# A change to a kernel

A Trainium2 kernel in raw Bass. Each change is traced through the code before it is run; then its result is given, and at the end why.

## The inputs

From the reference program:

~~~python
kernel_name = 'mk_sandwich_d1_jaxref_r4_703b8e'
_drawn_inputs = setup_inputs
def setup_inputs(seed: int=0):
    np.random.seed(seed)
    _w = jnp.asarray
    def _L0_attn_setup():
        import jax, jax.numpy as jnp
        import numpy as np
        B, L, D_MODEL, D_STATE = (8, 1024, 256, 64)
        key = jax.random.key(seed)
        k1, k2, k3, k4 = jax.random.split(key, 4)
        u = jax.random.normal(k1, (B, L, D_MODEL), dtype=jnp.float32)
        A_log = jnp.log(jnp.arange(1, D_STATE + 1, dtype=jnp.float32))
        D = jax.random.normal(k2, (D_MODEL,), dtype=jnp.float32)
        C_re = jax.random.normal(k3, (D_MODEL, D_STATE), dtype=jnp.float32)
        C_im = jax.random.normal(k4, (D_MODEL, D_STATE), dtype=jnp.float32)
        log_dt = jnp.log(jnp.full((D_MODEL,), 0.01, dtype=jnp.float32))
        return {'u': u, 'A_log': A_log, 'D': D, 'C_re': C_re, 'C_im': C_im, 'log_dt': log_dt}
    _L0_attn_in = _L0_attn_setup()
    def _L0_ffn_setup():
        import jax, jax.numpy as jnp
        import numpy as np
        E = 8
        K = 2
        DIM = 256
        DFF = 512
        def _moe(x, Wg, bg, w1, w2):
            B, S, D = x.shape
            t = x.reshape(-1, D)
            logits = t @ Wg.T + bg
            probs = jax.nn.softmax(logits, axis=-1)
            topw, topi = jax.lax.top_k(probs, K)
            topw = topw / jnp.sum(topw, axis=-1, keepdims=True)
            combine = jnp.sum(jax.nn.one_hot(topi, E, dtype=t.dtype) * topw[..., None], axis=1)
            def body(acc, packed):
                w1e, w2e, ce = packed
                h = t @ w1e.T
                gate, up = jnp.split(h, 2, axis=-1)
                a = jax.nn.silu(gate) * up
                o = a @ w2e.T
                return (acc + ce[:, None] * o, None)
            out, _ = jax.lax.scan(body, jnp.zeros_like(t), (w1, w2, combine.T))
            return out.reshape(B, S, D)
        key = jax.random.key(seed)
        ks = jax.random.split(key, 5)
        B, S = (4, 512)
        x = jax.random.normal(ks[0], (B, S, DIM), dtype=jnp.float32)
        Wg = jax.random.normal(ks[1], (E, DIM), dtype=jnp.float32) * 0.02
        bg = jax.random.normal(ks[2], (E,), dtype=jnp.float32) * 0.02
        w1 = jax.random.normal(ks[3], (E, DFF, DIM), dtype=jnp.float32) * 0.02
        w2 = jax.random.normal(ks[4], (E, DIM, DFF // 2), dtype=jnp.float32) * 0.02
        return {'x': x, 'Wg': Wg, 'bg': bg, 'w1': w1, 'w2': w2}
    _L0_ffn_in = _L0_ffn_setup()
    _d = {'L0_attn_u': _L0_attn_in['u'], 'L0_attn_A_log': _L0_attn_in['A_log'], 'L0_attn_D': _L0_attn_in['D'], 'L0_attn_C_re': _L0_attn_in['C_re'], 'L0_attn_C_im': _L0_attn_in['C_im'], 'L0_attn_log_dt': _L0_attn_in['log_dt'], 'L0_ffn_Wg': _L0_ffn_in['Wg'], 'L0_ffn_bg': _L0_ffn_in['bg'], 'L0_ffn_w1': _L0_ffn_in['w1'], 'L0_ffn_w2': _L0_ffn_in['w2']}
    _x0 = _d['L0_attn_u']
    _d['L0_attn_u'] = jax.random.normal(jax.random.fold_in(jax.random.key(seed), 1), (8, 2048, 256), dtype=_x0.dtype)
    del _x0
    return _d
def setup_inputs(seed=0):
    import zlib
    import numpy as np
    out = dict(_drawn_inputs(seed))
    spreads = {'L0_attn_log_dt': (-4.605170249938965, 0.2)}
    factors = {}
    for name, (base, spread) in spreads.items():
        noise = np.random.default_rng([zlib.crc32(name.encode()), seed]).standard_normal(out[name].shape)
        drawn = base * np.exp(spread * noise) if base else spread * noise
        out[name] = jnp.asarray(drawn.astype(out[name].dtype))
    for name, factor in factors.items():
        out[name] = (out[name] * factor).astype(out[name].dtype)
    return out
~~~

## The kernel

This version passes the check below. Parts that the changes do not touch are left out, as marked.

~~~python
from contextlib import ExitStack
import numpy as np
import concourse.bass as bass
from concourse import mybir
F32 = mybir.dt.float32
I32 = mybir.dt.int32
ALU = mybir.AluOpType
ACT = mybir.ActivationFunctionType
AX = mybir.AxisListType
PE, SP = mybir.EngineType.PE, mybir.EngineType.SP
P = 128
B, L, C = 8, 2048, 256
NS = 64
E, K2 = 8, 2
DFF = 512
HF = DFF // 2
CH = L // P
NT = B * CH
KC = C // P
GB = 4
NG = NT // GB
PARTS = 4
GP = NG // PARTS
TP = NT // PARTS
CAPT = TP + 1
CAPR = CAPT * P
MT = TP * K2 + E
MP = MT // 2
SG = 8
NSG = C // SG
PR = SG // 2
NQ = 16
EPS = 1e-5
class Steps:
    def __init__(self, engine, sem, per, at, done=0):
        self.engine, self.sem, self.per, self.at, self.done = engine, sem, per, at, done
    def __call__(self, instruction):
        instruction.then_inc(self.sem, 1)
        self.done += 1
    def wait(self):
        self.engine.wait_ge(self.sem, self.at * self.per + self.done)
    def end(self):
        assert self.done == self.per, (self.done, self.per)
def ssm_moe_block(nc, u, A_log, D, C_re, log_dt, Wg, bg, w1, w2, out):
    ctx = ExitStack()
    with ctx:
        def sem(name):
            return ctx.enter_context(nc.semaphore(name))
        def sems(name, n=2):
            return [sem(f"{name}{i}") for i in range(n)]
        def region(name, words, dt=F32):
            return ctx.enter_context(nc.sbuf_tensor(name, [P, words], dt))
        class Carve:
            def __init__(self, base, size):
                self.base, self.size, self.at = base, size, 0
            def take(self, *shape):
                n = int(np.prod(shape))
                v = self.base[:, self.at:self.at + n]
                self.at += n
                assert self.at <= self.size, (self.at, self.size)
                names = " ".join(f"d{i}" for i in range(len(shape)))
                if len(shape) == 1:
                    return v
                return v.rearrange(f"p ({names}) -> p {names}", **{f"d{i}": s for i, s in enumerate(shape)})
            def two(self, *shape):
                return [self.take(*shape), self.take(*shape)]
        def scratch(name, shape):
            return nc.dram_tensor(name, shape, F32, kind="Internal").ap()
# ... lines 69 to 77 left out
        PSZ = C * TP
        hid = region("hid", PARTS * PSZ)
        H = hid[:, :].rearrange("p (q c t) -> p q c t", q=PARTS, c=C)
# ... lines 81 to 86 left out
        before = small.take(P)
        ones = small.take(P)
# ... lines 89 to 103 left out
        chosen, seen = [small.two(E * GB) for _ in range(2)]
# ... lines 105 to 125 left out
        zero_row = tabs.take(C)
        tile_no = tabs.take(MT)
        steps_k = tabs.take(TP)
# ... lines 129 to 173 left out
        banks = ctx.enter_context(nc.psum_tensor("banks", [P, 8 * 512], F32))
        def bank(i, n=1):
            return banks[:, 512 * i:512 * (i + n)]
# ... lines 177 to 190 left out
        rp = [bank(7)[:, 2 * GB * E + 2 * E * i:2 * GB * E + 2 * E * i + 2 * E] for i in range(2)]
        passed = sem("passed")
        const_in, const_ready, exp_ready, table_ready, ct_psum = (
            sem("const_in"), sem("const_ready"), sem("exp_ready"), sem("table_ready"), sem("ct_psum"))
        a_loaded, a_dve, a_scale, a_done = sems("a_loaded", 4), sems("a_dve", 4), sems("a_scale", 4), sems("a_done", 4)
        k_arg, k_exp, k_mm = sems("k_arg"), sems("k_exp"), sems("k_mm")
        k_row, k_tr, k_ready, t_stored = sem("k_row"), sem("k_tr"), sem("k_ready"), sem("t_stored")
        w_loaded, w_psum, w_copied, w_stored = sem("w_loaded"), sem("w_psum"), sem("w_copied"), sem("w_stored")
        s_toep, s_arg, s_exp, s_coef = sems("s_toep"), sems("s_arg"), sems("s_exp"), sems("s_coef")
        s_in, s_state, s_out, s_copied = sems("s_in"), sems("s_state"), sems("s_out"), sems("s_copied")
        weights_in, tabs_ready = sem("weights_in"), sem("tabs_ready")
        b_x, b_saved, b_pre, b_rstd, b_y = sems("b_x"), sems("b_saved"), sems("b_pre"), sems("b_rstd"), sems("b_y")
        b_dve, b_eg = sems("b_dve"), sems("b_eg")
        b_tp, b_tT, b_lt, b_rank, b_sent = sems("b_tp"), sems("b_tT"), sems("b_lt"), sem("b_rank"), sems("b_sent")
        q_dve, q_padded = sem("q_dve"), sem("q_padded")
        m_in, m_xp, m_xT, m_h, m_gate, m_a = (
            sems("m_in"), sems("m_xp"), sems("m_xT"), sems("m_h"), sems("m_gate"), sems("m_a"))
        m_ap, m_aT, m_o, m_oc, m_out = sems("m_ap"), sems("m_aT"), sems("m_o"), sems("m_oc"), sems("m_out")
        f_x, f_idx, f_got, f_dve, f_scale, f_z, f_saved = (
            sems("f_x"), sems("f_idx"), sems("f_got"), sems("f_dve"), sems("f_scale"), sems("f_z"), sems("f_saved"))
        def apart(engine):
            engine.sem_inc(passed, 1)
        CONSTS = 20
        TABLES = 6
        K_STEPS = 3
        A_DVE = 11
        B_PRE = 25
        B_DVE = 31
        Q_DVE = 22
        F_DVE = 20
        B_VAR1, B_BIAS, B_SUM = 10, 11, 15
        B_ROWS, B_LG, B_GAP, B_SEEN, B_IDX = 4, 5, 13, 19, 28
        F_SUM, F_VAR, F_BIAS = 8, 18, 19
        ROUNDS = NG // 4
        K_ROUNDS = ROUNDS // 2
        K_HALF = K_ROUNDS // 2
        GU = GP // 2
        MU = MP // 2
        SENT = 16 * K2 * GB
        CY = 8
        NCY = GP // 2
        def after(engine, sem_, value):
            if not (isinstance(value, int) and value == 0):
                engine.wait_ge(sem_, value)
        def loop(engine, count, body):
            body(0)
            with engine.Fori(0, count - 1) as i:
                body(i + 1)
        def cycles(engine, cycle, m, b, f):
            first = m == 0 or b == 0 or f == 0
            if first:
                cycle(0, m, b, f, False)
            with engine.Fori(0, NCY - 1 - first) as i:
                cycle(i + 1 if first else i, m, b, f, False)
            cycle(NCY - 1, m, b, f, True)
        def following(i, b, last):
            return (b, i + 1) if not last else (b + 1, 0) if b + 1 < PARTS else None
        class Pair:
            def __init__(self, p, i, c):
                self.p, self.s, self.u, self.j = p, c % 2, MU * p + CY // 2 * i + c // 2, CY * i + c
        block = ctx.enter_context(nc.Block())
        @block.sync
        def _(sp):
# ... lines 254 to 262 left out
            def w_load(n):
                after(sp, w_psum, n)
                for v, w in ((wrow1, w1), (wrow2, w2)):
                    sp.dma_start(v, w.rearrange("e (j p) k -> p e j k", p=P)[:, bass.ds(n, 1)].rearrange("p o j k -> p (o j) k")).then_inc(w_loaded, 16)
            def w_store(n):
                sp.wait_ge(w_copied, 2 * n + 2)
                for v, w in ((wst1, w1_dram), (wst2, w2_dram)):
                    sp.dma_start(w[:, :, bass.ds(n, 1), :].rearrange("p k o n -> p k (o n)"), v).then_inc(w_stored, 16)
            def a_round(n, first=False, last=False):
                for s in range(4):
                    after(sp, a_done[s], n)
                    sp.dma_start(slots[:, s], u_rows[:, bass.ds(4 * GB * n + GB * s, GB), :]).then_inc(a_loaded[s], 16)
                if not first:
                    w_store(n - 1)
                if not last:
                    w_load(n + 1)
# ... lines 279 to 283 left out
            w_store(ROUNDS - 1)
            def b_load(n, s):
                after(sp, b_saved[s], 16 * n)
                if not isinstance(n, int):
                    apart(sp)
                after(sp, b_dve[s], B_DVE * (n - 1) + B_ROWS if not isinstance(n, int) or n else 0)
                sp.dma_start(slots[:, s], u_rows[:, bass.ds(2 * GB * n + GB * s, GB), :]).then_inc(b_x[s], 16)
            def b_save(n, s):
                sp.wait_ge(b_pre[s], B_PRE * n + B_SUM)
                sp.dma_start(x2_rows[:, bass.ds(2 * GB * n + GB * s, GB), :], slots[:, s]).then_inc(b_saved[s], 16)
# ... lines 294 to 308 left out
            def m_load(pair, tiles):
                after(sp, m_xp[pair.s], pair.u)
                if not isinstance(pair.u, int):
                    apart(sp)
                lists = list_dram[pair.p].rearrange("(n r) c -> n r c", r=P)
                for t, at in enumerate(tiles):
                    sp.dma_start(xin[pair.s][:, t, :], lists[bass.ds(at, 1)].rearrange("o r c -> r (o c)")).then_inc(m_in[pair.s], 16)
            def two_pairs(p, i, c):
                v = nc.values_load_multi_w_load_instructions(in_tile[0:1, p, bass.ds(2 * CY * i + 2 * c, 4)], engines=(SP,),
                                                             min_val=0, max_val=E * CAPT - 1)[1]
                return {c: v[0:2], c + 1: v[2:4]}
            def m_first(p):
                sp.wait_ge(q_dve, Q_DVE * p + 2)
                sp.wait_ge(tabs_ready, 3)
                for e in range(0, E, 4):
                    ends_at = nc.values_load_multi_w_load_instructions(idx_pad[0:1, e:e + 4], engines=(SP,), min_val=0, max_val=E * CAPR - P)[1]
                    for at in ends_at:
                        sp.dma_start(list_dram[p][bass.ds(at, P), :], zero_row).then_inc(q_padded, 16)
                sp.wait_ge(q_dve, Q_DVE * (p + 1))
                sp.wait_ge(q_padded, 16 * E * (p + 1))
                for s in range(2):
                    sp.wait_ge(b_sent[s], SENT * GU * (p + 1))
                tiles = two_pairs(p, 0, 0)
                tiles.update(two_pairs(p, 0, 2))
                for c in range(4):
                    m_load(Pair(p, 0, c), tiles[c])
            def f_store(n, s):
                sp.wait_ge(f_dve[s], F_DVE * (n + 1))
                sp.dma_start(out_rows[:, bass.ds(2 * GB * n + GB * s, GB), :], fx[s]).then_inc(f_saved[s], 16)
            def f_load(n, s):
                after(sp, f_saved[s], 16 * n)
                if not isinstance(n, int):
                    apart(sp)
                sp.wait_ge(b_saved[s], 16 * (n + 1))
                sp.dma_start(fx[s], x2_rows[:, bass.ds(2 * GB * n + GB * s, GB), :]).then_inc(f_x[s], 16)
            def cycle(i, m, b, f, last):
                tiles = {}
                ahead = b is not None and following(i, b, last) is not None
                for k in range(CY):
                    if m is not None:
                        if k % 2 == 0:
                            tiles.update(two_pairs(m, i, k + 4))
                        m_load(Pair(m, i, k + 4), tiles[k + 4])
                    if ahead and k == 1:
                        for s in range(2):
                            b_load(GU * b + i + 1, s)
                    if f is not None and k == 2 and not (f == 0 and isinstance(i, int) and i == 0):
                        f_store(GU * f + i - 1, 1)
                    if f is not None and k == 3:
                        for s in range(2):
                            f_load(GU * f + i, s)
                    if ahead and k in (5, 6):
                        b_save(GU * b + i + 1, k - 5)
                    if f is not None and k == 7:
                        f_store(GU * f + i, 0)
# ... lines 364 to 374 left out
        def _(pool):
# ... lines 376 to 391 left out
            def exponents(g, s, sem_):
                pool.tensor_tensor(arg[s], wd[:, bass.ds(PR * g, PR)].unsqueeze(2).broadcast_to([P, PR, P + 1]),
                                   iota_l.unsqueeze(1).broadcast_to([P, PR, P + 1]), ALU.mult).then_inc(sem_, 1)
            def power(of, sem_):
                pool.tensor_tensor(of[2], of[0], minus_half, ALU.pow).then_inc(sem_, 1)
            def a_round(n, with_k):
                for s in range(4):
                    if with_k:
                        for d in range(2):
                            after(pool, k_exp[d], 4 * n + s)
                            exponents(8 * n + 2 * s + d, d, k_arg[d])
                    pool.wait_ge(a_dve[s], A_DVE * n + A_DVE - 1)
                    power(norm4[s], a_scale[s])
# ... lines 405 to 412 left out
            def s_exponents(n):
                for s in range(2):
                    after(pool, s_exp[s], 2 * n)
                    pool.tensor_tensor(
                        vrow[s], dt_row[:, bass.ds(2 * SG * n + SG * s, SG)].rearrange("p (q m) -> p q m", m=2).unsqueeze(3).broadcast_to([P, PR, 2, NS]),
                        a_row.unsqueeze(1).unsqueeze(1).broadcast_to([P, PR, 2, NS]), ALU.mult).then_inc(s_arg[s], 1)
                    exponents(2 * n + s, s, s_arg[s])
            loop(pool, NSG // 2, s_exponents)
            def send(n, s):
                pool.wait_ge(b_dve[s], B_DVE * n + B_IDX)
                if not isinstance(n, int):
                    apart(pool)
                for k in range(K2):
                    for t in range(GB):
                        pool.indirect_dma_start(list_dram[send.part], bass.IndirectOffsetOnAxis(idx[s][:, k, t:t + 1], 0),
                                                slots[:, 2 + s, t, :], None).then_inc(b_sent[s], 16)
            def gather(n, s):
                after(pool, f_dve[s], F_DVE * n)
                pool.wait_ge(f_idx[s], n + 1)
                if not isinstance(n, int):
                    apart(pool)
                for k in range(K2):
                    for t in range(GB):
                        pool.indirect_dma_start(gat[s][:, k, t, :], None, eo_dram[gather.part],
                                                bass.IndirectOffsetOnAxis(idx_f[s][:, k, t:t + 1], 0)).then_inc(f_got[s], 16)
            def y_power(n, s):
                pool.wait_ge(b_pre[s], B_PRE * n + B_VAR1)
                power(norm4[s], b_rstd[s])
            def x_power(n, s):
                pool.wait_ge(b_pre[s], B_PRE * n + B_PRE)
                power(norm8[s], b_rstd[s])
            def share_power(n, s):
                pool.wait_ge(b_dve[s], B_DVE * n + B_GAP)
                pool.tensor_tensor(eg[s], e_base, gap[s], ALU.pow).then_inc(b_eg[s], 1)
            def o_power(n, s):
                pool.wait_ge(f_dve[s], F_DVE * n + F_VAR)
                power(norm4[2 + s], f_scale[s])
            def cycle(i, m, b, f, last):
                ahead = b is not None and following(i, b, last) is not None
                if b is not None:
                    nb, send.part = GU * b + i, b
                    for s in range(2):
                        if ahead:
                            y_power(nb + 1, s)
                        share_power(nb, s)
                if f is not None:
                    nf, gather.part = GU * f + i, f
                    o_power(nf, 0)
                if b is not None:
                    for s in range(2):
                        send(nb, s)
                        if ahead:
                            x_power(nb + 1, s)
                if f is not None:
                    o_power(nf, 1)
                    if not last:
                        for s in range(2):
                            gather(nf + 1, s)
            def first_gather(f):
                for s in range(2):
                    pool.wait_ge(m_out[s], 16 * MU * (f + 1))
                gather.part = f
                for s in range(2):
                    gather(GU * f, s)
            for s in range(2):
                y_power(0, s)
            for s in range(2):
                x_power(0, s)
            cycles(pool, cycle, None, 0, None)
            pool.memset(zero_row, 0.0).then_inc(tabs_ready, 1)
            pool.iota(tile_no, [[1, MT]], base=0, channel_multiplier=0, allow_small_or_imprecise_dtypes=True).then_inc(tabs_ready, 1)
            pool.iota(steps_k, [[P, TP]], base=0, channel_multiplier=0, allow_small_or_imprecise_dtypes=True).then_inc(tabs_ready, 1)
            for p in range(PARTS):
                if p == 1:
                    pool.wait_ge(q_dve, Q_DVE * 2)
                if p:
                    first_gather(p - 1)
                cycles(pool, cycle, p, p + 1 if p + 1 < PARTS else None, p - 1 if p else None)
            first_gather(PARTS - 1)
            cycles(pool, cycle, None, None, PARTS - 1)
        @block.scalar
        def _(act):
# ... lines 495 to 499 left out
            def store_blocks(q):
                h, first = divmod(C // NQ * q, P)
                act.wait_ge(k_ready, K_STEPS * (h + 1))
                v = k_pad[first:first + C // NQ, h, P - 1:2 * P - 1]
                skew = bass.AP(v.tensor, v.offset, [v.ap[0], [-1, P], [1, P]])
                act.dma_start(toep_dram[C // NQ * q:C // NQ * q + C // NQ], skew).then_inc(t_stored, 16)
# ... lines 506 to 525 left out
            def s_powers(n, s):
                act.wait_ge(s_arg[s], 2 * n + 1)
                after(act, s_in[s], n)
                act.activation(e1[s].rearrange("p q (h n) -> p q h n", h=3)[:, :, 0:3:2, :], vrow[s], ACT.Exp,
                               scale=rev_pos).then_inc(s_exp[s], 1)
                act.wait_ge(s_arg[s], 2 * n + 2)
                after(act, s_coef[s], 2 * n)
                act.activation(e2[s], arg[s], ACT.Exp, scale=-1.0).then_inc(s_exp[s], 1)
            def s_copy(n, s):
                act.wait_ge(s_out[s], n + 1)
                for m in range(2):
                    last = act.activation(
                        H[:, :, bass.ds(2 * SG * n + SG * s, SG), :].rearrange("p q (c m) t -> p m c q t", m=2)[:, m],
                        yp[s][:, m].rearrange("p c (q t) -> p c q t", q=PARTS), ACT.Copy)
                last.then_inc(s_copied[s], 1)
            s_powers(0, 0)
            s_powers(0, 1)
            def s_step(n):
                for s in range(2):
                    s_powers(n + 1, s)
                    s_copy(n, s)
# ... lines 547 to 549 left out
            for s in range(2):
                act.wait_ge(s_copied[s], NSG // 2)
            def b_apply(n, s):
                act.wait_ge(b_x[s], 16 * (n + 1))
                act.wait_ge(b_pre[s], B_PRE * n + B_BIAS)
                for t in range(GB):
                    last = act.activation(slots[:, s, t, :], slots[:, s, t, :], ACT.Identity, bias=norm4[s][3][:, t:t + 1])
                last.then_inc(b_y[s], 1)
            def b_copy(n, s):
                after(act, b_lt[1 - s], n + s)
                for h in range(2):
                    act.wait_ge(b_tp[s], 2 * n + h + 1)
                    act.activation(tTs[h], tp[h], ACT.Copy).then_inc(b_tT[s], 1)
            def m_xcopy(pair):
                act.wait_ge(m_xp[pair.s], pair.u + 1)
                after(act, m_h[pair.s], pair.u)
                act.activation(xT[pair.s], px, ACT.Copy).then_inc(m_xT[pair.s], 1)
            def m_silu(pair):
                act.wait_ge(m_h[pair.s], pair.u + 1)
                after(act, m_a[pair.s], pair.u)
                act.activation(gate[pair.s], ph[pair.s][:, :, 0:HF], ACT.Silu).then_inc(m_gate[pair.s], 1)
            def m_ocopy(pair):
                act.wait_ge(m_o[pair.s], pair.u + 1)
                after(act, m_out[pair.s], 16 * pair.u)
                act.activation(o_b[pair.s], po, ACT.Copy).then_inc(m_oc[pair.s], 1)
                act.wait_ge(m_oc[pair.s], pair.u + 1)
                eouts = eo_dram[pair.p].rearrange("(j t r) c -> r j t c", t=2, r=P)
                act.dma_start(eouts[:, bass.ds(pair.j, 1)].rearrange("r o t c -> r (o t) c"), o_b[pair.s]).then_inc(m_out[pair.s], 16)
            def f_apply(n, s):
                act.wait_ge(f_dve[s], F_DVE * n + F_BIAS)
                for t in range(GB):
                    last = act.activation(gat[s][:, 1, t, :], gat[s][:, 0, t, :], ACT.Identity,
                                          scale=norm4[2 + s][2][:, t:t + 1], bias=norm4[2 + s][3][:, t:t + 1])
                last.then_inc(f_z[s], 1)
            def cycle(i, m, b, f, last):
                ahead = b is not None and following(i, b, last) is not None
                for k in range(CY):
                    if m is not None:
                        m_silu(Pair(m, i, k + 2))
                        m_xcopy(Pair(m, i, k + 4))
                        m_ocopy(Pair(m, i, k))
                    if b is not None and k in (0, 1):
                        b_copy(GU * b + i, k)
                    if ahead and k in (2, 3):
                        b_apply(GU * b + i + 1, k - 2)
                    if f is not None and k in (5, 7):
                        f_apply(GU * f + i, (k - 5) // 2)
            for s in range(2):
                b_apply(0, s)
# ... lines 599 to 622 left out
        def _(dve):
            def moments(st, tiles, s, w, of):
                for t in range(GB):
                    st(dve.bn_stats(stats[w][s][:, t, :], tiles(t)))
# ... lines 627 to 647 left out
            st.end()
            def bias(st, of):
                st(dve.tensor_tensor(of[3], of[1], of[2], ALU.mult))
            def a_round(n):
                def a_moments(s):
                    dve.wait_ge(a_loaded[s], 16 * (n + 1))
                    moments(Steps(dve, a_dve[s], A_DVE, n), lambda t: slots[:, s, t, :], s % 2, s // 2, norm4[s])
                def a_bias(s):
                    st = Steps(dve, a_dve[s], A_DVE, n, A_DVE - 1)
                    dve.wait_ge(a_scale[s], n + 1)
                    st.wait()
                    bias(st, norm4[s])
                    st.end()
# ... lines 661 to 709 left out
            def bt(v):
                return v.unsqueeze(2).broadcast_to([P, GB, E])
            def be(v):
                return v.unsqueeze(1).broadcast_to([P, GB, E])
            def scan_out(p, i, s, t):
                return H[:, p, :, bass.ds(2 * GB * i + GB * s + t, 1)].rearrange("p c o -> p (c o)")
            def b_moments(p, i, s):
                n = GU * p + i
                after(dve, b_y[s], n)
                if not isinstance(n, int):
                    apart(dve)
                st = Steps(dve, b_pre[s], B_PRE, n)
                moments(st, lambda t: scan_out(p, i, s, t), s, 0, norm4[s])
                assert st.done == B_VAR1
            def b_bias(n, s):
                st = Steps(dve, b_pre[s], B_PRE, n, B_VAR1)
                dve.wait_ge(b_rstd[s], 2 * n + 1)
                st.wait()
                bias(st, norm4[s])
                assert st.done == B_BIAS
            def b_sum(p, i, s):
                n = GU * p + i
                st = Steps(dve, b_pre[s], B_PRE, n, B_BIAS)
                x = slots[:, s]
                dve.wait_ge(b_y[s], n + 1)
                if not isinstance(n, int):
                    apart(dve)
                for t in range(GB):
                    st(dve.scalar_tensor_tensor(x[:, t, :], scan_out(p, i, s, t), norm4[s][2][:, t:t + 1], x[:, t, :], ALU.mult, ALU.add))
                assert st.done == B_SUM
                st.wait()
                moments(st, lambda t: x[:, t, :], s, 1, norm8[s])
                st.end()
            def b_rows(n, s):
                st = Steps(dve, b_dve[s], B_DVE, n)
                x, rows = slots[:, s], slots[:, 2 + s]
                after(dve, b_sent[s], SENT * n)
                dve.wait_ge(b_rstd[s], 2 * n + 2)
                dve.wait_ge(b_pre[s], B_PRE * (n + 1))
                for t in range(GB):
                    st(dve.tensor_scalar(rows[:, t, :], x[:, t, :], norm8[s][1][:, t:t + 1], norm8[s][2][:, t:t + 1], ALU.add, ALU.mult))
                assert st.done == B_ROWS
            def b_choose(n, s):
                st = Steps(dve, b_dve[s], B_DVE, n, B_ROWS)
                dve.wait_ge(b_lt[s], n + 1)
                st(dve.tensor_tensor(lg[s], lp[s], be(bg_row), ALU.add))
                st.wait()
                st(dve.tensor_reduce(best[s], lg[s], AX.X, ALU.max))
                st.wait()
                st(dve.tensor_tensor(tmp[s], lg[s], bt(best[s]), ALU.is_equal))
                st.wait()
                st(dve.tensor_tensor(tmp2[s], tmp[s], be(rev_e), ALU.mult))
                st.wait()
                st(dve.tensor_reduce(pick[s], tmp2[s], AX.X, ALU.max))
                st.wait()
                st(dve.tensor_tensor(oh1[s], be(rev_e), bt(pick[s]), ALU.is_equal))
                st.wait()
                st(dve.scalar_tensor_tensor(lg2[s], oh1[s], -1e30, lg[s], ALU.mult, ALU.add))
                st.wait()
                st(dve.tensor_reduce(best2[s], lg2[s], AX.X, ALU.max))
                st.wait()
                st(dve.tensor_tensor(gap[s], best2[s], best[s], ALU.subtract))
                assert st.done == B_GAP
                st(dve.tensor_tensor(tmp[s], lg2[s], bt(best2[s]), ALU.is_equal))
                st.wait()
                st(dve.tensor_tensor(tmp2[s], tmp[s], be(rev_e), ALU.mult))
                st.wait()
                st(dve.tensor_reduce(pick[s], tmp2[s], AX.X, ALU.max))
                st.wait()
                st(dve.tensor_tensor(oh2[s], be(rev_e), bt(pick[s]), ALU.is_equal))
                st.wait()
                by_tile = chosen[s].rearrange("p (e t) -> p t e", e=E)
                st(dve.tensor_tensor(by_tile, oh1[s], oh2[s], ALU.add))
                st.wait()
                st(dve.tensor_tensor_scan(seen[s], scan_keep, chosen[s], 0.0, ALU.mult, ALU.add))
                assert st.done == B_SEEN
            def b_places(n, s):
                st = Steps(dve, b_dve[s], B_DVE, n, B_SEEN)
                by_tile = chosen[s].rearrange("p (e t) -> p t e", e=E)
                at = 2 * GB * n + GB * s
                st.wait()
                st(dve.tensor_tensor(pos[s], seen[s].rearrange("p (e t) -> p t e", e=E), by_tile, ALU.subtract))
                dve.wait_ge(b_rank, n + 1)
                st(dve.tensor_tensor(rank_base[s], rp[s][:, 0:E], run, ALU.add))
                st.wait()
                st(dve.tensor_tensor(pos[s], pos[s], be(rank_base[s]), ALU.add))
                st(dve.tensor_tensor(run, rp[s][:, E:2 * E], run, ALU.add))
                st.wait()
                st(dve.tensor_tensor(tmp[s], oh1[s], pos[s], ALU.mult))
                st(dve.tensor_tensor(tmp2[s], oh2[s], pos[s], ALU.mult))
                st.wait()
                st(dve.tensor_reduce(slot_tab[:, 0, bass.ds(at, GB)], tmp[s], AX.X, ALU.add))
                st(dve.tensor_reduce(slot_tab[:, 1, bass.ds(at, GB)], tmp2[s], AX.X, ALU.add))
                st.wait()
                after(dve, b_sent[s], SENT * n)
                st(dve.tensor_scalar(idx[s], slot_tab[:, :, bass.ds(at, GB)], 0.0, None, ALU.add))
                assert st.done == B_IDX
            def b_shares(n, s):
                st = Steps(dve, b_dve[s], B_DVE, n, B_IDX)
                at = 2 * GB * n + GB * s
                dve.wait_ge(b_eg[s], n + 1)
                st(dve.tensor_scalar(wsum[s], eg[s], 1.0, None, ALU.add))
                st.wait()
                st(dve.reciprocal(w_tab[:, 0, bass.ds(at, GB)], wsum[s]))
                st.wait()
                st(dve.tensor_tensor(w_tab[:, 1, bass.ds(at, GB)], w_tab[:, 0, bass.ds(at, GB)], eg[s], ALU.mult))
                st.end()
                st.wait()
# ... lines 818 to 862 left out
            def m_mul(pair):
                dve.wait_ge(m_gate[pair.s], pair.u + 1)
                after(dve, m_ap[pair.s], pair.u)
                dve.tensor_tensor(act_b[pair.s], gate[pair.s], ph[pair.s][:, :, HF:DFF], ALU.mult).then_inc(m_a[pair.s], 1)
            def m_acopy(pair):
                dve.wait_ge(m_ap[pair.s], pair.u + 1)
                after(dve, m_o[pair.s], pair.u)
                dve.tensor_copy(aT[pair.s], pa).then_inc(m_aT[pair.s], 1)
            def f_places(n, s):
                after(dve, f_got[s], SENT * n)
                if not isinstance(n, int):
                    apart(dve)
                dve.tensor_copy(idx_f[s], slot_tab_i[:, :, bass.ds(2 * GB * n + GB * s, GB)]).then_inc(f_idx[s], 1)
            def f_sum(n, s):
                st = Steps(dve, f_dve[s], F_DVE, n)
                at = 2 * GB * n + GB * s
                dve.wait_ge(f_got[s], SENT * (n + 1))
                for t in range(GB):
                    st(dve.tensor_scalar(gat[s][:, 0, t, :], gat[s][:, 0, t, :], w_tab[:, 0, bass.ds(at + t, 1)], None, ALU.mult))
                st.wait()
                for t in range(GB):
                    st(dve.scalar_tensor_tensor(gat[s][:, 0, t, :], gat[s][:, 1, t, :], w_tab[:, 1, bass.ds(at + t, 1)],
                                                gat[s][:, 0, t, :], ALU.mult, ALU.add))
                assert st.done == F_SUM
            def f_moments(n, s):
                st = Steps(dve, f_dve[s], F_DVE, n, F_SUM)
                st.wait()
                moments(st, lambda t: gat[s][:, 0, t, :], s, 2, norm4[2 + s])
                assert st.done == F_VAR
            def f_bias(n, s):
                st = Steps(dve, f_dve[s], F_DVE, n, F_VAR)
                dve.wait_ge(f_scale[s], n + 1)
                st.wait()
                bias(st, norm4[2 + s])
                assert st.done == F_BIAS
            def f_add(n, s):
                st = Steps(dve, f_dve[s], F_DVE, n, F_BIAS)
                dve.wait_ge(f_x[s], 16 * (n + 1))
                dve.wait_ge(f_z[s], n + 1)
                st(dve.tensor_tensor(fx[s], fx[s], gat[s][:, 1], ALU.add))
                st.end()
            def cycle(i, m, b, f, last):
                nb = GU * b + i if b is not None else None
                nf = GU * f + i if f is not None else None
                to = following(i, b, last) if b is not None else None
                for k in range(CY):
                    if f is not None and k == 7:
                        f_bias(nf, 1)
                    if m is not None:
                        m_acopy(Pair(m, i, k + 1))
                        m_mul(Pair(m, i, k + 2))
                    if b is not None:
                        if k == 0:
                            b_rows(nb, 0)
                            b_rows(nb, 1)
                        elif k in (1, 2):
                            b_choose(nb, k - 1)
                        elif k == 3:
                            b_places(nb, 0)
                            b_places(nb, 1)
                        elif k == 4:
                            b_shares(nb, 0)
                            b_shares(nb, 1)
                    if to:
                        if k in (0, 1):
                            b_moments(*to, k)
                        elif k in (2, 3):
                            b_bias(nb + 1, k - 2)
                        elif k in (4, 5):
                            b_sum(*to, k - 4)
                    if f is not None:
                        if k == 2:
                            f_sum(nf, 0)
                        elif k == 3:
                            f_moments(nf, 0)
                        elif k == 4:
                            f_bias(nf, 0)
                        elif k == 5:
                            f_sum(nf, 1)
                            if not last:
                                f_places(nf + 1, 0)
                                f_places(nf + 1, 1)
                        elif k == 6:
                            f_moments(nf, 1)
                            f_add(nf, 0)
                        elif k == 7:
                            f_add(nf, 1)
# ... lines 950 to 957 left out
            cycles(dve, cycle, None, 0, None)
            dve.wait_ge(tabs_ready, 3)
            tile_table(0)
            for p in range(PARTS):
# ... lines 962 to 983 left out
        def _(pe):
# ... lines 985 to 990 left out
            def w_transpose(n):
                pe.wait_ge(w_loaded, 32 * (n + 1))
                after(pe, w_copied, 2 * n)
                for k in range(KC):
                    for j in range(DFF // P):
                        pe.transpose(wp1[:, k, P * j:P * j + P], wrow1[:, j, P * k:P * k + P], ident)
                    for j in range(C // P):
                        last = pe.transpose(wp2[:, k, P * j:P * j + P], wrow2[:, j, P * k:P * k + P], ident)
                last.then_inc(w_psum, 1)
# ... lines 1000 to 1021 left out
            def channel(m):
                return H[:, :, bass.ds(m, 1), :].rearrange("p q o t -> p q (o t)")
            def s_inputs(n, s):
                pe.wait_ge(s_exp[s], 2 * n + 1)
                after(pe, s_state[s], n)
                for q in range(PR):
                    for m in range(2):
                        last = pe.matmul(xp[s][:, q, :].rearrange("p (q t) -> p q t", q=PARTS), e1[s][:, q, NS * m:NS * m + P],
                                         channel(2 * SG * n + SG * s + 2 * q + m), start=(m == 0), stop=(m == 1))
                last.then_inc(s_in[s], 1)
# ... lines 1032 to 1046 left out
            def s_step(n):
                s_inputs(n, 1)
                s_outputs(n, 0)
                s_inputs(n + 1, 0)
                s_outputs(n, 1)
# ... lines 1052 to 1055 left out
            for s in range(2):
                pe.wait_ge(s_copied[s], NSG // 2)
            def b_transpose(n, s, over):
                pe.wait_ge(b_dve[s], B_DVE * n + B_ROWS)
                for h in range(2):
                    if over is None:
                        after(pe, b_tT[1 - s], 2 * (n + s))
                    else:
                        pe.wait_ge((m_xT, m_aT)[h][over[h].s], over[h].u + 1)
                    for t in range(2):
                        for k in range(KC):
                            last = pe.transpose(tp[h][:, t, k, :], slots[:, 2 + s, 2 * h + t, P * k:P * k + P], ident)
                    last.then_inc(b_tp[s], 1)
            def b_logits(n, s):
                if s == 0:
                    after(pe, b_dve[1], B_DVE * n)
                else:
                    pe.wait_ge(b_dve[0], B_DVE * n + B_LG)
                for t in range(GB):
                    if t % 2 == 0:
                        pe.wait_ge(b_tT[s], 2 * n + t // 2 + 1)
                    for k in range(KC):
                        last = pe.matmul(lp[s][:, t, :], tTs[t // 2][:, t % 2, k, :], wgT[:, k, :], start=(k == 0), stop=(k == KC - 1))
                last.then_inc(b_lt[s], 1)
            def b_ranks(n):
                for s in range(2):
                    pe.wait_ge(b_dve[s], B_DVE * n + B_SEEN)
                for s in range(2):
                    for v, w in ((before, 0), (ones, 1)):
                        last = pe.matmul(rp[s][:, E * w:E * w + E], v, seen[s].rearrange("p (e t) -> p e t", e=E)[:, :, GB - 1],
                                         start=True, stop=True)
                last.then_inc(b_rank, 1)
            def two_pairs(p, i, c):
                v = nc.values_load_multi_w_load_instructions(tile_e[0:1, p, bass.ds(2 * CY * i + 2 * c, 4)], engines=(PE,),
                                                             min_val=0, max_val=E - 1)[1]
                return {c: v[0:2], c + 1: v[2:4]}
            def m_xtr(pair):
                pe.wait_ge(m_in[pair.s], 32 * (pair.u + 1))
                after(pe, m_xT[1 - pair.s], pair.u + pair.s)
                for t in range(2):
                    for k in range(KC):
                        last = pe.transpose(px[:, t, k, :], xin[pair.s][:, t, P * k:P * k + P], ident)
                last.then_inc(m_xp[pair.s], 1)
            def m_up(pair, experts):
                pe.wait_ge(m_xT[pair.s], pair.u + 1)
                after(pe, m_a[pair.s], pair.u)
                for t, e in enumerate(experts):
                    for k in range(KC):
                        last = pe.matmul(ph[pair.s][:, t, :], xT[pair.s][:, t, k, :], W1[:, k, bass.ds(e, 1), :].rearrange("p o n -> p (o n)"),
                                         start=(k == 0), stop=(k == KC - 1))
                last.then_inc(m_h[pair.s], 1)
            def m_atr(pair):
                pe.wait_ge(m_a[pair.s], pair.u + 1)
                after(pe, m_aT[1 - pair.s], pair.u + pair.s)
                for t in range(2):
                    for k in range(KC):
                        last = pe.transpose(pa[:, t, k, :], act_b[pair.s][:, t, P * k:P * k + P], ident)
                last.then_inc(m_ap[pair.s], 1)
            def m_down(pair, experts):
                pe.wait_ge(m_aT[pair.s], pair.u + 1)
                after(pe, m_oc[1 - pair.s], pair.u + pair.s)
                for t, e in enumerate(experts):
                    for k in range(KC):
                        last = pe.matmul(po[:, t, :], aT[pair.s][:, t, k, :], W2[:, k, bass.ds(e, 1), :].rearrange("p o n -> p (o n)"),
                                         start=(k == 0), stop=(k == KC - 1))
                last.then_inc(m_o[pair.s], 1)
            def cycle(i, m, b, f, last):
                nb = GU * b + i if b is not None else None
                of = {}
                for k in range(CY):
                    if m is not None:
                        if k == 0:
                            of.update(two_pairs(m, i, 0))
                        if k % 2 == 0:
                            of.update(two_pairs(m, i, k + 2))
                        m_up(Pair(m, i, k + 2), of[k + 2])
                        if b is not None and k in (1, 2):
                            pe.wait_ge(b_tT[k - 1], 2 * nb + 2)
                        m_atr(Pair(m, i, k + 1))
                    if b is not None and k in (1, 2):
                        b_logits(nb, k - 1)
                    if m is not None:
                        m_xtr(Pair(m, i, k + 4))
                        m_down(Pair(m, i, k), of[k])
                    if b is not None and k in (0, 1):
                        b_transpose(nb, k, None if m is None else (Pair(m, i, k + 4), Pair(m, i, k + 1)))
                    if b is not None and k == 2:
                        b_ranks(nb)
            cycles(pe, cycle, None, 0, None)
            pe.wait_ge(weights_in, 32)
            pe.wait_ge(b_tT[1], 2 * GU)
            for p in range(PARTS):
                pairs = [Pair(p, 0, c) for c in range(MP)]
                if p == 0:
# ... lines 1150 to 1174 left out
_INS = ["L0_attn_u", "L0_attn_A_log", "L0_attn_D", "L0_attn_C_re", "L0_attn_log_dt",
        "L0_ffn_Wg", "L0_ffn_bg", "L0_ffn_w1", "L0_ffn_w2"]
_OUTS = [((B, L, C), "float32")]
def kernel(**inputs):
# ... lines 1179 to 1182 left out
    for name in _INS:
        a = np.ascontiguousarray(inputs[name])
        arrays[f"in_{name}_dram"] = a
        args.append(nc.dram_tensor(f"in_{name}_dram", a.shape, mybir.dt.from_np(a.dtype), kind="ExternalInput").ap())
    for i, (shape, dtype) in enumerate(_OUTS):
        args.append(nc.dram_tensor(f"out_{i}_dram", shape, mybir.dt.from_np(np.dtype(dtype)), kind="ExternalOutput").ap())
# ... lines 1189 to 1192 left out
~~~

## The check

Each version is built for the chip and then run in the instruction-level simulator with its race detector on. The run must end, and the outputs must be finite and agree with the reference within bounds. A version can fail by a data race, a semaphore race, a deadlock, NaN or inf, wrong values, a read of memory that it has not written, or a refusal by the build. The simulator fills memory that was never written with NaN and refuses most reads of bytes that still belong to an earlier tile.

## Change 1, to the kernel above

~~~diff
--- before.py
+++ after.py
@@ -201,7 +201,7 @@
         weights_in, tabs_ready = sem("weights_in"), sem("tabs_ready")
         b_x, b_saved, b_pre, b_rstd, b_y = sems("b_x"), sems("b_saved"), sems("b_pre"), sems("b_rstd"), sems("b_y")
         b_dve, b_eg = sems("b_dve"), sems("b_eg")
-        b_tp, b_tT, b_lt, b_rank, b_sent = sems("b_tp"), sems("b_tT"), sems("b_lt"), sem("b_rank"), sems("b_sent")
+        b_tp, b_tT, b_lt, b_rank, b_sent = sems("b_tp"), sems("b_tT"), sems("b_lt"), sems("b_rank"), sems("b_sent")
         q_dve, q_padded = sem("q_dve"), sem("q_padded")
         m_in, m_xp, m_xT, m_h, m_gate, m_a = (
             sems("m_in"), sems("m_xp"), sems("m_xT"), sems("m_h"), sems("m_gate"), sems("m_a"))
@@ -219,7 +219,7 @@
         Q_DVE = 22
         F_DVE = 20
         B_VAR1, B_BIAS, B_SUM = 10, 11, 15
-        B_ROWS, B_LG, B_GAP, B_SEEN, B_IDX = 4, 5, 13, 19, 28
+        B_ROWS, B_LG, B_GAP, B_SEEN, B_RUN, B_IDX = 4, 5, 13, 19, 23, 28
         F_SUM, F_VAR, F_BIAS = 8, 18, 19
         ROUNDS = NG // 4
         K_ROUNDS = ROUNDS // 2
@@ -344,6 +344,11 @@
             def cycle(i, m, b, f, last):
                 tiles = {}
                 ahead = b is not None and following(i, b, last) is not None
+                if m is None and b is not None:
+                    for s in range(2):
+                        b_load(GU * b + i + 1, s)
+                        b_save(GU * b + i + 1, s)
+                    return
                 for k in range(CY):
                     if m is not None:
                         if k % 2 == 0:
@@ -435,6 +440,10 @@
                     for t in range(GB):
                         pool.indirect_dma_start(gat[s][:, k, t, :], None, eo_dram[gather.part],
                                                 bass.IndirectOffsetOnAxis(idx_f[s][:, k, t:t + 1], 0)).then_inc(f_got[s], 16)
+            def make_constants():
+                pool.memset(zero_row, 0.0).then_inc(tabs_ready, 1)
+                pool.iota(tile_no, [[1, MT]], base=0, channel_multiplier=0, allow_small_or_imprecise_dtypes=True).then_inc(tabs_ready, 1)
+                pool.iota(steps_k, [[P, TP]], base=0, channel_multiplier=0, allow_small_or_imprecise_dtypes=True).then_inc(tabs_ready, 1)
             def y_power(n, s):
                 pool.wait_ge(b_pre[s], B_PRE * n + B_VAR1)
                 power(norm4[s], b_rstd[s])
@@ -449,6 +458,23 @@
                 power(norm4[2 + s], f_scale[s])
             def cycle(i, m, b, f, last):
                 ahead = b is not None and following(i, b, last) is not None
+                if b == 0 and last:
+                    make_constants()
+                if m is None and b is not None:
+                    nb, send.part = GU * b + i, b
+                    for s in range(2):
+                        y_power(nb + 1, s)
+                        share_power(nb, s)
+                        send(nb, s)
+                        x_power(nb + 1, s)
+                    return
+                if m is None:
+                    nf, gather.part = GU * f + i, f
+                    for s in range(2):
+                        o_power(nf, s)
+                        if not last:
+                            gather(nf + 1, s)
+                    return
                 if b is not None:
                     nb, send.part = GU * b + i, b
                     for s in range(2):
@@ -479,9 +505,6 @@
             for s in range(2):
                 x_power(0, s)
             cycles(pool, cycle, None, 0, None)
-            pool.memset(zero_row, 0.0).then_inc(tabs_ready, 1)
-            pool.iota(tile_no, [[1, MT]], base=0, channel_multiplier=0, allow_small_or_imprecise_dtypes=True).then_inc(tabs_ready, 1)
-            pool.iota(steps_k, [[P, TP]], base=0, channel_multiplier=0, allow_small_or_imprecise_dtypes=True).then_inc(tabs_ready, 1)
             for p in range(PARTS):
                 if p == 1:
                     pool.wait_ge(q_dve, Q_DVE * 2)
@@ -583,6 +606,11 @@
                 last.then_inc(f_z[s], 1)
             def cycle(i, m, b, f, last):
                 ahead = b is not None and following(i, b, last) is not None
+                if m is None and b is not None:
+                    for s in range(2):
+                        b_copy(GU * b + i, s)
+                        b_apply(GU * b + i + 1, s)
+                    return
                 for k in range(CY):
                     if m is not None:
                         m_silu(Pair(m, i, k + 2))
@@ -789,11 +817,12 @@
                 at = 2 * GB * n + GB * s
                 st.wait()
                 st(dve.tensor_tensor(pos[s], seen[s].rearrange("p (e t) -> p t e", e=E), by_tile, ALU.subtract))
-                dve.wait_ge(b_rank, n + 1)
+                dve.wait_ge(b_rank[s], n + 1)
                 st(dve.tensor_tensor(rank_base[s], rp[s][:, 0:E], run, ALU.add))
                 st.wait()
                 st(dve.tensor_tensor(pos[s], pos[s], be(rank_base[s]), ALU.add))
                 st(dve.tensor_tensor(run, rp[s][:, E:2 * E], run, ALU.add))
+                assert st.done == B_RUN
                 st.wait()
                 st(dve.tensor_tensor(tmp[s], oh1[s], pos[s], ALU.mult))
                 st(dve.tensor_tensor(tmp2[s], oh2[s], pos[s], ALU.mult))
@@ -905,6 +934,25 @@
                 nb = GU * b + i if b is not None else None
                 nf = GU * f + i if f is not None else None
                 to = following(i, b, last) if b is not None else None
+                if m is None and b is not None:
+                    for s in range(2):
+                        b_rows(nb, s)
+                        b_moments(*to, s)
+                        b_choose(nb, s)
+                        b_places(nb, s)
+                        b_bias(nb + 1, s)
+                        b_shares(nb, s)
+                        b_sum(*to, s)
+                    return
+                if m is None:
+                    for s in range(2):
+                        f_sum(nf, s)
+                        f_moments(nf, s)
+                        if not last:
+                            f_places(nf + 1, s)
+                        f_bias(nf, s)
+                        f_add(nf, s)
+                    return
                 for k in range(CY):
                     if f is not None and k == 7:
                         f_bias(nf, 1)
@@ -1066,25 +1114,25 @@
                         for k in range(KC):
                             last = pe.transpose(tp[h][:, t, k, :], slots[:, 2 + s, 2 * h + t, P * k:P * k + P], ident)
                     last.then_inc(b_tp[s], 1)
-            def b_logits(n, s):
-                if s == 0:
-                    after(pe, b_dve[1], B_DVE * n)
-                else:
-                    pe.wait_ge(b_dve[0], B_DVE * n + B_LG)
+            def b_logits(n, s, alone):
+                if s == 1:
+                    pe.wait_ge(b_dve[0], B_DVE * n + (B_RUN if alone else B_LG))
+                elif not isinstance(n, int) or n:
+                    pe.wait_ge(b_dve[1], B_DVE * (n - 1) + B_RUN)
                 for t in range(GB):
                     if t % 2 == 0:
                         pe.wait_ge(b_tT[s], 2 * n + t // 2 + 1)
                     for k in range(KC):
                         last = pe.matmul(lp[s][:, t, :], tTs[t // 2][:, t % 2, k, :], wgT[:, k, :], start=(k == 0), stop=(k == KC - 1))
                 last.then_inc(b_lt[s], 1)
-            def b_ranks(n):
-                for s in range(2):
+            def b_ranks(n, of):
+                for s in of:
                     pe.wait_ge(b_dve[s], B_DVE * n + B_SEEN)
-                for s in range(2):
+                for s in of:
                     for v, w in ((before, 0), (ones, 1)):
                         last = pe.matmul(rp[s][:, E * w:E * w + E], v, seen[s].rearrange("p (e t) -> p e t", e=E)[:, :, GB - 1],
                                          start=True, stop=True)
-                last.then_inc(b_rank, 1)
+                    last.then_inc(b_rank[s], 1)
             def two_pairs(p, i, c):
                 v = nc.values_load_multi_w_load_instructions(tile_e[0:1, p, bass.ds(2 * CY * i + 2 * c, 4)], engines=(PE,),
                                                              min_val=0, max_val=E - 1)[1]
@@ -1122,6 +1170,12 @@
             def cycle(i, m, b, f, last):
                 nb = GU * b + i if b is not None else None
                 of = {}
+                if m is None:
+                    for s in range(2):
+                        b_transpose(nb, s, None)
+                        b_logits(nb, s, True)
+                        b_ranks(nb, (s,))
+                    return
                 for k in range(CY):
                     if m is not None:
                         if k == 0:
@@ -1133,14 +1187,14 @@
                             pe.wait_ge(b_tT[k - 1], 2 * nb + 2)
                         m_atr(Pair(m, i, k + 1))
                     if b is not None and k in (1, 2):
-                        b_logits(nb, k - 1)
+                        b_logits(nb, k - 1, False)
                     if m is not None:
                         m_xtr(Pair(m, i, k + 4))
                         m_down(Pair(m, i, k), of[k])
                     if b is not None and k in (0, 1):
                         b_transpose(nb, k, None if m is None else (Pair(m, i, k + 4), Pair(m, i, k + 1)))
                     if b is not None and k == 2:
-                        b_ranks(nb)
+                        b_ranks(nb, (1, 0))
             cycles(pe, cycle, None, 0, None)
             pe.wait_ge(weights_in, 32)
             pe.wait_ge(b_tT[1], 2 * GU)
~~~

### Trace

1. The hunks, in order.
 - `b_rank` becomes `sems("b_rank")`, one semaphore per side s.
 - A constant `B_RUN` = 23 is added.
 - sp `cycle`: early branch for m None with b set: load and save, per s.
 - pool: `make_constants` holds the memset and two iotas (zero_row, tile_no, steps_k; `tabs_ready`).
 - pool `cycle`: calls it when `b == 0 and last`; early branches for b alone and f alone. The old three instructions after the cycles go.
 - act `cycle`: early branch for b alone.
 - dve: `b_places` waits `b_rank[s]` and asserts `B_RUN`; early branches for b alone and f alone.
 - pe: `b_logits` gets `alone` and new `b_dve` waits (bank 7); `b_ranks(n, of)` increments per s; early branch for m None.

2. Constants. NG = 32, GP = 8, GU = 4, NCY = 4, SENT = 128. In `b_places` after B_SEEN = 19: pos 20, rank_base 21, pos 22, run 23, so the B_RUN assertion holds. tmp 24, tmp2 25, two reduces 27, idx 28 = B_IDX. `cycles(..., None, 0, None)` runs i = 0, then 1 and 2 in the Fori, then 3 with last. `following(3, 0, True)` is (1, 0), so `ahead` is true in all four trips and the early branches lose no condition.

3. Can the b-alone order deadlock? Trip nb = 0, s = 0.
 - dve `b_rows(0,0)` needs `b_rstd[0]` 2 and `b_pre[0]` 25, from the work on group 0 ahead of the cycles (dve's part of that is left out). `b_dve[0]` reaches 4.
 - sp `b_load(1,0)` needs `b_saved[0]` 16 and `b_dve[0]` 4.
 - dve `b_moments(0,1,0)` needs `b_y[0]` 1, from `b_apply(0, s)`; `b_pre[0]` goes to 35. Pool `y_power(1,0)` waits 35.
 - pe transposes on `b_dve[0]` 4, act copies, pe `b_logits(0,0)` gives `b_lt[0]` 1, dve `b_choose` reaches 19, pe `b_ranks` gives `b_rank[0]` 1, dve reaches 28.
 - Pool `share_power` at 13, then `send` at 28. dve `b_bias(1,0)` needs `b_rstd[0]` 3, already from `y_power`; `b_shares` needs `b_eg[0]` 1, issued before `send`.
 - act `b_apply(1,0)` needs `b_x[0]` 32 and `b_pre[0]` 36, then dve `b_sum` gets `b_y[0]` 2, reaching 40 and 50. sp `b_save(1,0)` at 40, pool `x_power(1,0)` at 50.
 Then every engine reaches s = 1, beginning with `b_rows(0,1)`, on which pe and sp wait. No cycle.

4. Middle trip nb = 2 and last nb = 3. `b_rows(2,0)` needs `b_sent[0]` 256, `b_rstd[0]` 6 and `b_pre[0]` 75, which `send(1,0)`, `x_power(2,0)` and `b_sum(2)` of trip 1 give. At nb = 3, `b_load(4,s)` needs `b_saved[s]` 64 and `b_dve[s]` 97, which `b_save(3,s)` and `b_rows(3,s)` give. The first combined cycle takes nb = 4 with these counts complete.

5. Bank 7 holds rp, and lp must be assumed there too (its line is left out). The Trainium skill's PSUM page says that two engines on one bank and quadrant at once collide, whatever the address. Can pe write while dve reads, in the alone trips?
 - `b_logits(n,0)` waits `b_dve[1] >= 31(n-1) + 23`, past the last read of rp[1], `run`. pe itself had waited `31(n-1) + 23` on side 0 before `b_logits(n-1,1)`.
 - `b_ranks(n,(0,))` waits `31n + 19`, past the lp[0] read at 5.
 - `b_logits(n,1,True)` waits `b_dve[0] >= 31n + 23`, past both reads of rp[0]. Here `alone` picks B_RUN.
 - `b_ranks(n,(1,))` waits `b_dve[1]` at 19.
 dve starts each read only on `b_lt[s]` or `b_rank[s]`, so the two alternate strictly.

6. The same bank in combined cycles. `b_ranks(nb, (1, 0))` waits for both SEEN counts, writes rp[1], increments `b_rank[1]`, writes rp[0], increments `b_rank[0]`. Could dve read rp while pe still writes the other? `b_places(nb, 0)` runs first and waits `b_rank[0]`, the last increment; the TensorE page states that matmuls complete in program order. Both writes are therefore over. The next `b_logits(n,0)` waits `b_dve[1]` at `31(n-1) + 23` instead of 31n. Steps 24 to 31 read no PSUM. Side 0's `run` read is covered transitively: dve does `st.wait()` on `b_dve[0]` in `b_places(.,0)` before it issues side 1's steps of `b_places(.,1)`.

7. First use: n = 0 skips that wait by `elif not isinstance(n, int) or n`. At n = 4 it asks for 116 = 31·3 + 23, reached in the last alone trip. In a Fori n is an expression, and the wait is issued.

8. Shared SBUF. `run` written by `b_places(n,0)` is read by `b_places(n,1)`; the `st.wait()` after B_RUN lies between. `seen[s]` is rewritten by the next `b_choose` only after dve has met `b_rank[s]` at n + 1, so pe's read is over. norm8[s], read by `b_rows`, is rewritten in `b_sum`'s moments, after `b_choose` waited past those four steps. norm4[s] is rewritten by `b_moments(n+1)` after `b_y[s]` n + 1, which covers act's bias read. `tp` and `tTs` keep their waits: `b_tT[1 - s]` at 2(n + s) and `b_lt[1 - s]` at n + s.

9. Do the earlier constants overwrite live bytes? Where `tabs` lies is left out; an overlay on part 0 of `hid` is conceivable. Part 0 of H is last read by `b_moments(0,3,s)` and `b_sum(0,3,s)`, in trip 2. Pool leaves trip 2 only after `x_power(3,0)` and `x_power(3,1)`, which wait `b_pre[s] >= 100`, the end of `b_sum(3)`. The memset follows. The other routing buffers are used again for b = 1..3, while the constants are read, so the passing version already kept them apart. `b == 0 and last` holds once; `tabs_ready` reaches 3, and sp and dve still wait for 3.

10. The f-alone trips, nf = 12 to 15. Pool now puts `gather(nf+1, 0)` ahead of `o_power(nf, 1)`. Does that block? It waits `f_dve[0] >= 20(nf+1)`, so `f_add(nf,0)`, and `f_idx[0] >= nf + 2`, so `f_places`, which dve issues before it. `f_add(nf,0)` needs `f_x[0]`; sp reaches `f_load` after `f_store(nf-1, 1)`, whose `f_dve[1] >= 20nf` comes from the previous trip. It also needs `f_z[0]`, from act after F_BIAS, which needs `o_power(nf,0)`, already issued. None needs side 1 of this trip. gat[0] is overwritten only after `f_add` read it; idx_f[0] only after `f_got[0]` 128(nf+1). At nf = 15 `last` skips both.

11. Builder matters. No new operand kinds appear; one semaphore is added. pe's branch needs b not None; the only printed pe call with m None has b = 0. Lines 1150 to 1174 are left out and not judged.

12. Weighing. No fault is found. The riskiest new accesses are pe's per-side writes in bank 7 beside dve's reads, closed by `pe.wait_ge(b_dve[0], B_DVE * n + (B_RUN if alone else B_LG))` and the order `(1, 0)`. The early memset is closed by `x_power`'s wait. The forecast is that the version passes.

Verdict before the run: it passes the check (chance of passing: 88 in 100).

### Result

The version passed the check.

## Why change 1 passed

A near version deadlocked:

~~~text
DeadlockException: Deadlock detected!
simulate(): machine quiescent with 18 timeline(s) still parked — deadlock:
  core 0 I-13885: parked on SemWait { wait: SyncWait { sync_type: semaphore, id: 165, ant_name: Some("b_dve1"), wait_mode: sem_ge_imm, wait_value: Some(4), wait_reg: None }, receive_overhead_ns: 12 }
  core 0 I-234: parked on SemWait { wait: SyncWait { sync_type: semaphore, id: 165, ant_name: Some("b_dve1"), wait_mode: sem_ge_imm, wait_value: Some(4), wait_reg: None }, receive_overhead_ns: 0 }
[cut]
~~~

From that version to this one (the hunks that bear on the fault; one other is left out):

~~~diff
--- before.py
+++ after.py
@@ -345,4 +345,9 @@
                 tiles = {}
                 ahead = b is not None and following(i, b, last) is not None
+                if m is None and b is not None:
+                    for s in range(2):
+                        b_load(GU * b + i + 1, s)
+                        b_save(GU * b + i + 1, s)
+                    return
                 for k in range(CY):
                     if m is not None:
@@ -602,4 +607,9 @@
             def cycle(i, m, b, f, last):
                 ahead = b is not None and following(i, b, last) is not None
+                if m is None and b is not None:
+                    for s in range(2):
+                        b_copy(GU * b + i, s)
+                        b_apply(GU * b + i + 1, s)
+                    return
                 for k in range(CY):
                     if m is not None:
@@ -1116,12 +1126,12 @@
                         last = pe.matmul(lp[s][:, t, :], tTs[t // 2][:, t % 2, k, :], wgT[:, k, :], start=(k == 0), stop=(k == KC - 1))
                 last.then_inc(b_lt[s], 1)
-            def b_ranks(n, s, alone):
-                pe.wait_ge(b_dve[s], B_DVE * n + B_SEEN)
-                if not alone:
-                    pe.wait_ge(b_dve[1 - s], B_DVE * n + (B_LG if s == 0 else B_RUN))
-                for v, w in ((before, 0), (ones, 1)):
-                    last = pe.matmul(rp[s][:, E * w:E * w + E], v, seen[s].rearrange("p (e t) -> p e t", e=E)[:, :, GB - 1],
-                                     start=True, stop=True)
-                last.then_inc(b_rank[s], 1)
+            def b_ranks(n, of):
+                for s in of:
+                    pe.wait_ge(b_dve[s], B_DVE * n + B_SEEN)
+                for s in of:
+                    for v, w in ((before, 0), (ones, 1)):
+                        last = pe.matmul(rp[s][:, E * w:E * w + E], v, seen[s].rearrange("p (e t) -> p e t", e=E)[:, :, GB - 1],
+                                         start=True, stop=True)
+                    last.then_inc(b_rank[s], 1)
             def two_pairs(p, i, c):
                 v = nc.values_load_multi_w_load_instructions(tile_e[0:1, p, bass.ds(2 * CY * i + 2 * c, 4)], engines=(PE,),
@@ -1185,6 +1195,5 @@
                         b_transpose(nb, k, None if m is None else (Pair(m, i, k + 4), Pair(m, i, k + 1)))
                     if b is not None and k == 2:
-                        b_ranks(nb, 0, False)
-                        b_ranks(nb, 1, False)
+                        b_ranks(nb, (1, 0))
             cycles(pe, cycle, None, 0, None)
             pe.wait_ge(weights_in, 32)
~~~

The weakest place is the side order in the trips with `m is None`. There DVE finishes side 0, through `b_sum(*to, 0)`, before it issues `b_rows(nb, 1)`. `b_sum(1, 0)` waits for `b_y[0]` at 2, which `b_apply(1, 0)` gives. The scalar branch keeps this right by calling `b_copy(GU * b + i, s)` and then `b_apply(GU * b + i + 1, s)` inside one loop over s.

The near version lacked that branch, so both copies came before any apply. `b_copy(0, 1)` needed `b_tp[1]`, so `b_transpose(0, 1)`, which waits `b_dve[1]` at 4. That count comes from `b_rows(0, 1)`, behind the blocked `b_sum(1, 0)`. The message shows two instructions parked on `b_dve1` at 4: likely this transpose and `b_load(1, 1)`, which the old sync order issued before either save. The load is a victim, not part of the ring.

A second ring lay behind, not run: the old `b_ranks(nb, 1, False)` waited for `b_dve[0]` at B_RUN, while DVE reaches that only after `m_acopy` of pair 4, whose `m_atr` PE issues later. The order `(1, 0)` needs only the SEEN counts.

The deciding rule is from the code: each engine's waits run in program order, so the waits of all engines together must close no ring.

On a chip. No chip run of this version is shown, and a pass in the simulator leaves that open.

The trace in hindsight. The forecast was right. Step 3 decided it: it walked side 0 through `b_copy`, `b_apply` and `b_sum` to `b_rows(0,1)`, in the order that the scalar branch makes possible. The trace did not test the PE order in combined cycles for a ring; step 6 tested only bank 7. Step 12 ranked bank 7 and the early memset as riskiest, while the near version failed by the side order. Steps 5 and 9 rested partly on left-out lines for where lp and `tabs` lie; the pass settles those doubts in the simulator only.

To carry over. When one engine's work is regrouped from stage by stage to side by side, walk the first trip on every engine that feeds it and check that none still does side 1's earlier stage before side 0's later one where that earlier stage waits for work that the regrouped engine issues only behind its wait for the later one. Do the same for a wait moved to a later count, such as SEEN to RUN.
